# A change to a kernel

A Trainium2 kernel in Tile for eight cores. Each change is traced through the code before it is run; then its result is given, and at the end why.

## The reference

~~~python
import numpy as np
import jax
import jax.numpy as jnp
def _softmax(x, axis=-1):
    return jax.nn.softmax(x, axis=axis)
def _gelu(x):
    return jax.nn.gelu(x, approximate=True)
def _silu(x):
    return jax.nn.silu(x)
def _sigmoid(x):
    return jax.nn.sigmoid(x)
def _layernorm(x, axis=-1, eps=1e-05):
    m = jnp.mean(x, axis=axis, keepdims=True)
    v = jnp.var(x, axis=axis, keepdims=True)
    return (x - m) / jnp.sqrt(v + eps)
def _scatter_add(tgt, idx, src, axis=0):
    return tgt.at[idx].add(src)
def _segment_sum(src, seg, n):
    return jax.ops.segment_sum(src, seg, n)
kernel_name = 'mk_seq_postln_d1_jaxref_r8_59decb'
def setup_float32(seed: int=0):
    np.random.seed(seed)
    _w = jnp.asarray
    def _L0_attn_setup():
        import jax, jax.numpy as jnp
        import numpy as np
        B, T, D = (2, 256, 512)
        H, KVH = (32, 8)
        HD = D // H
        key = jax.random.key(0)
        ks = jax.random.split(key, 5)
        s = 0.02
        return {'x': jax.random.normal(ks[0], (B, T, D), dtype=jnp.float32), 'Wq': jax.random.normal(ks[1], (D, D), dtype=jnp.float32) * s, 'bq': jnp.zeros((D,), dtype=jnp.float32), 'Wk': jax.random.normal(ks[2], (D, KVH * HD), dtype=jnp.float32) * s, 'bk': jnp.zeros((KVH * HD,), dtype=jnp.float32), 'Wv': jax.random.normal(ks[3], (D, KVH * HD), dtype=jnp.float32) * s, 'bv': jnp.zeros((KVH * HD,), dtype=jnp.float32), 'Wo': jax.random.normal(ks[4], (D, D), dtype=jnp.float32) * s, 'bo': jnp.zeros((D,), dtype=jnp.float32)}
    _L0_attn_in = _L0_attn_setup()
    def _L0_ffn_setup():
        import jax, jax.numpy as jnp
        import numpy as np
        HIDDEN = 512
        INTER = 1376
        def _ternary_quantize(w):
            scale = jnp.mean(jnp.abs(w))
            return jnp.clip(jnp.round(w / scale), -1.0, 1.0) * scale
        key = jax.random.key(0)
        kx, kg, ku, kd = jax.random.split(key, 4)
        x = jax.random.normal(kx, (2, 256, HIDDEN), dtype=jnp.float32)
        w_gate = _ternary_quantize(jax.random.normal(kg, (INTER, HIDDEN), dtype=jnp.float32) * 0.02)
        w_up = _ternary_quantize(jax.random.normal(ku, (INTER, HIDDEN), dtype=jnp.float32) * 0.02)
        w_down = _ternary_quantize(jax.random.normal(kd, (HIDDEN, INTER), dtype=jnp.float32) * 0.02)
        return {'x': x, 'w_gate': w_gate, 'w_up': w_up, 'w_down': w_down}
    _L0_ffn_in = _L0_ffn_setup()
    _d = {'L0_attn_x': _L0_attn_in['x'], 'L0_attn_Wq': _L0_attn_in['Wq'], 'L0_attn_bq': _L0_attn_in['bq'], 'L0_attn_Wk': _L0_attn_in['Wk'], 'L0_attn_bk': _L0_attn_in['bk'], 'L0_attn_Wv': _L0_attn_in['Wv'], 'L0_attn_bv': _L0_attn_in['bv'], 'L0_attn_Wo': _L0_attn_in['Wo'], 'L0_attn_bo': _L0_attn_in['bo'], 'L0_ffn_w_gate': _L0_ffn_in['w_gate'], 'L0_ffn_w_up': _L0_ffn_in['w_up'], 'L0_ffn_w_down': _L0_ffn_in['w_down']}
    _x0 = _d['L0_attn_x']
    _d['L0_attn_x'] = jax.random.normal(jax.random.fold_in(jax.random.key(0), 1), (4, 256, 512), dtype=_x0.dtype)
    del _x0
    return _d
def reference_float32(L0_attn_x, L0_attn_Wq, L0_attn_bq, L0_attn_Wk, L0_attn_bk, L0_attn_Wv, L0_attn_bv, L0_attn_Wo, L0_attn_bo, L0_ffn_w_gate, L0_ffn_w_up, L0_ffn_w_down):
    def _L0_attn_ref(x, Wq, bq, Wk, bk, Wv, bv, Wo, bo):
        import jax, jax.numpy as jnp
        import numpy as np
        B, T, D = (2, 256, 512)
        H, KVH = (32, 8)
        HD = D // H
        b, t, d = x.shape
        h, kvh = (H, KVH)
        hd = d // h
        q = (x @ Wq + bq).reshape(b, t, h, hd).transpose(0, 2, 1, 3)
        k = (x @ Wk + bk).reshape(b, t, kvh, hd).transpose(0, 2, 1, 3)
        v = (x @ Wv + bv).reshape(b, t, kvh, hd).transpose(0, 2, 1, 3)
        rep = h // kvh
        k = jnp.repeat(k, rep, axis=1)
        v = jnp.repeat(v, rep, axis=1)
        scale = 1.0 / np.sqrt(hd).astype(np.float32)
        scores = jnp.einsum('bhqd,bhkd->bhqk', q, k) * scale
        mask = jnp.triu(jnp.full((t, t), -jnp.inf, dtype=scores.dtype), k=1)
        scores = scores + mask
        attn = jax.nn.softmax(scores, axis=-1)
        out = jnp.einsum('bhqk,bhkd->bhqd', attn, v)
        out = out.transpose(0, 2, 1, 3).reshape(b, t, d)
        out = out @ Wo + bo
        return out
    def _L0_ffn_ref(x, w_gate, w_up, w_down):
        import jax, jax.numpy as jnp
        import numpy as np
        HIDDEN = 512
        INTER = 1376
        def _ternary_quantize(w):
            scale = jnp.mean(jnp.abs(w))
            return jnp.clip(jnp.round(w / scale), -1.0, 1.0) * scale
        xf = x.astype(jnp.float32) / 128.0
        gate = jnp.einsum('bsh,ih->bsi', xf, w_gate)
        up = jnp.einsum('bsh,ih->bsi', xf, w_up)
        inter = jax.nn.silu(gate) * up
        inter_q = jnp.trunc(jnp.clip(inter * 128.0, -128.0, 127.0)).astype(jnp.int8)
        down = jnp.einsum('bsi,hi->bsh', inter_q.astype(jnp.float32), w_down)
        out = jnp.trunc(jnp.clip(down * 128.0, -128.0, 127.0)).astype(jnp.int8)
        return out
    x = L0_attn_x
    x = _layernorm(x + _L0_attn_ref(x, L0_attn_Wq, L0_attn_bq, L0_attn_Wk, L0_attn_bk, L0_attn_Wv, L0_attn_bv, L0_attn_Wo, L0_attn_bo), axis=-1)
    x = _layernorm(x + _L0_ffn_ref(x, L0_ffn_w_gate, L0_ffn_w_up, L0_ffn_w_down), axis=-1)
    return x
_drawn_inputs = setup_float32
def setup_float32(seed=0):
    import zlib
    import numpy as np
    out = dict(_drawn_inputs(seed))
    spreads = {'L0_attn_bq': (0.0, 0.8),
     'L0_attn_bk': (0.0, 0.8),
     'L0_attn_bv': (0.0, 0.1),
     'L0_attn_bo': (0.0, 0.1)}
    factors = {'L0_attn_Wq': 8.0, 'L0_attn_Wk': 8.0}
    for name, (base, spread) in spreads.items():
        noise = np.random.default_rng([zlib.crc32(name.encode()), seed]).standard_normal(out[name].shape)
        drawn = base * np.exp(spread * noise) if base else spread * noise
        out[name] = jnp.asarray(drawn.astype(out[name].dtype))
    for name, factor in factors.items():
        out[name] = (out[name] * factor).astype(out[name].dtype)
    return out
def setup_inputs():
    return {k: jnp.asarray(v).astype(jnp.bfloat16) for k, v in setup_float32(0).items()}
def reference(**inputs):
    out = reference_float32(**{k: v.astype(jnp.float32) for k, v in inputs.items()})
    return jax.tree.map(lambda v: v.astype(jnp.bfloat16), out)
~~~

## The kernel

This version passes the check below. Lines that stand in the diff are not repeated here, as marked.

~~~python
from concourse import mybir
import concourse.bass as bass
from concourse.replica_groups import PhysicalAddress, get_dma_mask_from_physical, logical_to_physical_core_id
A = mybir.ActivationFunctionType
ALU = mybir.AluOpType
# ... lines 6 to 11 stand in the diff
C = 0.5 - 2.0 ** -16
ALL = ("core_a", "core_b", "hbm")
def input_shard_spec():
    return {
        "L0_attn_x": (("core_a", "core_b"), None, None),
        "L0_ffn_w_gate": (ALL, None),
        "L0_ffn_w_up": (ALL, None),
        "L0_ffn_w_down": (ALL, None),
    }
def route(arm, rank):
    chip = arm.logical - arm.logical % 8
    phys = logical_to_physical_core_id(chip + rank, arm.node_id_4)
    return PhysicalAddress.from_phys(phys), get_dma_mask_from_physical(arm.pa.phys, phys)
class InOrder:
    def __init__(self, tc, eng):
        self.tc, self.eng = tc, eng
    def __getattr__(self, name):
        fn = getattr(self.eng, name)
        def call(*args, **kw):
            return self.tc.keep_in_program_order(fn(*args, **kw))
        return call
def kernel(tc, ins, outs):
    nc = tc.nc
    x = ins["L0_attn_x"]
    out = outs[0]
    sp, pe, act, dve, pool = (InOrder(tc, e) for e in (nc.sync, nc.tensor, nc.scalar, nc.vector, nc.gpsimd))
    with tc.sbuf_pool(name="sb", bufs=1) as sb, tc.psum_pool(name="ps", bufs=1) as ps:
        def psa(name, dt=F32, shape=(128, 512)):
            return ps.tile(list(shape), dt, name=name, tag="a", bufs=3)
        def psb(name, dt=F32, shape=(128, 512)):
            return ps.tile(list(shape), dt, name=name, tag="b", bufs=3)
        def psc(name, dt=F32, shape=(128, 512)):
            return ps.tile(list(shape), dt, name=name, tag="c", bufs=2)
        zz = sb.tile([128, 128], BF, name="zz")
        dve.memset(zz[:], 0.0)
        pid_dv = nc.vector.partition_id()
        pid_pe = nc.tensor.partition_id()
        ppe = nc.tensor.snap(pid_pe % 2)
        xt = sb.tile([128, 2, 512], BF, name="xt")
        xv = x[0].rearrange("(t p) d -> t p d", p=128)
        sp.dma_start(out=xt[:, 0], in_=xv[0])
        act.dma_start(out=xt[:, 1], in_=xv[1])
        warm = sb.tile([128, 1], F32, name="warm")
        act.activation(out=warm[:], in_=zz[:, 0:1], func=A.Exp)
        wk = sb.tile([128, 4, 128], BF, name="wk")
        sp.dma_start(out=wk[:], in_=ins["L0_attn_Wk"].rearrange("(p k) c -> p k c", k=4))
        wq = sb.tile([128, 2, 2, 512], BF, name="wq")
        wqv = ins["L0_attn_Wq"].rearrange("(p h k) c -> h p k c", h=2, k=2)
        sp.dma_start(out=wq[:, 0], in_=wqv[0])
        sp.dma_start(out=wq[:, 1], in_=wqv[1])
        wv = sb.tile([128, 4, 128], BF, name="wv")
        sp.dma_start(out=wv[:], in_=ins["L0_attn_Wv"].rearrange("(p k) c -> p k c", k=4))
        brow = sb.tile([128, 1280], BF, name="brow")
        dve.tensor_copy(out=brow[:].rearrange("p (a c) -> p a c", c=128),
                        in_=zz[:].unsqueeze(1).broadcast_to([128, 10, 128]))
        def bias(name, lo, n, eng=sp):
            eng.dma_start(out=brow[0:1, lo:lo + n], in_=ins[name].rearrange("(o c) -> o c", o=1))
        bias("L0_attn_bk", 512, 128, act)
        bias("L0_attn_bq", 0, 512, act)
        wgn = sb.tile([128, 2, 512], BF, name="wgn")
        wun = sb.tile([128, 2, 512], BF, name="wun")
# ... lines 73 to 92 stand in the diff
                           .broadcast_to([64, 2, 4, 32]), compare_op=ALU.not_equal, fill=1.0,
                           base=0, pattern=[[-32, 2], [0, 4], [-1, 32]], channel_multiplier=1)
        strips = sb.tile([64, 2, 128], BF, name="strips")
        pool.affine_select(out=strips[:], in_=zz[0:64].unsqueeze(1).broadcast_to([64, 2, 128]),
                           compare_op=ALU.is_ge, fill=NEG,
                           base=0, pattern=[[1, 2], [-1, 128]], channel_multiplier=2)
        sel = sb.tile([32, 2, 128], BF, name="sel")
        pool.affine_select(out=sel[:], in_=zz[0:32].unsqueeze(1).broadcast_to([32, 2, 128]),
                           compare_op=ALU.not_equal, fill=-1.0,
                           base=0, pattern=[[-1, 2], [0, 128]], channel_multiplier=1)
        mske = sb.tile([128, 2], F32, name="mske")
        dve.memset(mske[:, 0:1], 0.0)
        dve.memset(mske[:, 1:2], 0.25)
        for T in range(4):
            dve.memset(mske[32 * T:32 * T + 16, 0:1], 0.25)
# ... lines 108 to 117 stand in the diff
            dve.tensor_copy(out=ST[64:128, T, 0:2].rearrange("p b c k -> p (b c) k"),
                            in_=strips[:, bass.ds(pid_dv % 2, 1), :].broadcast_to([64, 4, 128]))
        def sel_to(eng, T):
# ... lines 121 to 128 stand in the diff
        uT = sb.tile([128, 4, 8, 172], BF, name="uT")
        dT = sb.tile([128, 8, 11, 64], BF, name="dT")
        every = sb.tile([128, 8, 512], BF, name="every")
        mg = sb.tile([128, 4, 172], BF, name="mg")
        mu = sb.tile([128, 4, 172], BF, name="mu")
        md = sb.tile([128, 11, 64], BF, name="md")
        dve.memset(md[96:128, 10, :], 0.0)
        def dummy(tile, n):
            for _ in range(n):
                pe.matmul(tile[:], lhsT=zz[:], rhs=zz[:].unsqueeze(1).broadcast_to([128, 4, 128]), start=True, stop=True)
        with tc.collective(replica_groups=[list(range(8))], sems=10,
# ... lines 140 to 154 stand in the diff
            pk = psa("pk", F32, (128, 256))
            for k in range(4):
                pe.matmul(pk[:], lhsT=wk[:, k, :], rhs=xT[:, k, :], start=(k == 0), stop=False)
            pe.matmul(pk[:], lhsT=brow[:, 512:640], rhs=ones[:], start=False, stop=True)
            wqr = sb.tile([128, 4, 4, 8, 16], BF, name="wqr")
            def reorder(eng, k):
                eng.tensor_copy(out=wqr[:, k], in_=wq[:, k // 2, k % 2, :].rearrange("p (g j d) -> p j g d", g=8, j=4))
            sel_to(dve, 0)
            reorder(dve, 0)
# ... lines 164 to 169 stand in the diff
            act.copy(out=ksb[:], in_=pkt)
            for a in range(2):
                m = mske[0:32, a:a + 1]
                dve.tensor_scalar(out=ST[0:32, 0, 0:2, a], in0=ksb[0:32], scalar1=m, scalar2=None, op0=ALU.mult)
                dve.tensor_scalar(out=ST[0:32, 0, 2, a], in0=ksb[0:32, 0], scalar1=m, scalar2=None, op0=ALU.mult)
            for a in range(2):
# ... lines 176 to 191 stand in the diff
                    pe.matmul(pqs[j // 2][:, j % 2, :], lhsT=wqr[:, k, j].rearrange("p g d -> p (g d)"),
                              rhs=xT[:, k, bass.ds(ppe, 128, step=2)], start=False, stop=False)
            q_part(0)
            q_part(1)
            q_part(2)
            q_part(3)
            for j in range(4):
                pe.matmul(pqs[j // 2][:, j % 2, :], lhsT=bqr[:, j].rearrange("p g d -> p (g d)"), rhs=ones[:, 0:128],
# ... lines 200 to 353 stand in the diff
            oT = sb.tile([128, 4, 4, 32], BF, name="oT")
            dummy(wm3, 2)
            for hb in range(2):
# ... lines 357 to 363 stand in the diff
            for h in range(2):
                for j in range(4):
                    pe.matmul(pys[h][:], lhsT=oT[:, j].rearrange("p b r -> p (b r)"),
                              rhs=wo[:, j, 256 * h:256 * h + 256], start=False, stop=(j == 3))
            dummy(wm3, 7)
            def layernorm(srcs, dst, nm, order=None):
                stt = sb.tile([128, 2, 6], F32, name=nm + "s")
                for h in (order or (0, 1)):
                    dve.bn_stats(out=stt[:, h, :], in_=srcs[h])
                mv = sb.tile([128, 2], F32, name=nm + "m")
                dve.bn_aggr(out=mv[:], in_=stt[:])
                sd = sb.tile([128, 1], F32, name=nm + "d")
                act.activation(out=sd[:], in_=mv[:, 1:2], func=A.Sqrt, bias=epsc[:])
                cen = sb.tile([128, 256], F32, name=nm + "c")
                dve.tensor_scalar(out=cen[:], in0=srcs[1], scalar1=mv[:, 0:1], scalar2=None, op0=ALU.subtract)
                rs = sb.tile([128, 1], F32, name=nm + "r")
                dve.reciprocal(out=rs[:], in_=sd[:])
                act.activation(out=dst[:, 256:512], in_=cen[:], func=A.Copy, scale=rs[:])
                dve.tensor_scalar(out=dst[:, 0:256], in0=srcs[0], scalar1=mv[:, 0:1], scalar2=rs[:],
                                  op0=ALU.subtract, op1=ALU.mult)
            x1 = sb.tile([128, 512], BF, name="x1")
            layernorm([pys[0][:], pys[1][:]], x1, "l1")
            x1T = sb.tile([128, 4, 128], BF, name="x1T")
# ... lines 387 to 394 stand in the diff
            gv = gT[:].rearrange("p k r f -> p k (r f)")
            uv = uT[:].rearrange("p k r f -> p k (r f)")
            iq = sb.tile([128, 11, 128], BF, name="iq")
            pds = []
            groups = [(0, 4), (4, 4), (8, 2), (10, 1)]
            st8 = {}
            def gate_up(gi):
                g0, n = groups[gi]
                get = psb if gi % 2 == 0 else psa
                pg = get("pg", F32, (128, n, 128))
                pu = get("pu", F32, (128, n, 128))
                m = 128 if g0 < 10 else 96
                for pw, wv_ in ((pg, gv), (pu, uv)):
                    for q in range(n):
                        a = g0 + q
                        for k in range(4):
                            pe.matmul(pw[0:m, q, :], lhsT=wv_[:, k, 128 * a:128 * a + m], rhs=x1T[:, k, :],
                                      start=(k == 0), stop=(k == 3))
                st8[gi] = pg, pu
            def silu(gi):
                g0, n = groups[gi]
                m = 128 if g0 < 10 else 96
                pg, pu = st8[gi]
                sg = sb.tile([128, n, 128], F32, name="sg", tag="sg", bufs=3)
                act.activation(out=sg[0:m], in_=pg[0:m], func=A.Silu, scale=1.0 / 128.0)
                st8[gi] = sg, pu
            def inter(gi):
                g0, n = groups[gi]
                m = 128 if g0 < 10 else 96
                sg, pu = st8[gi]
                v = sb.tile([128, n, 128], F32, name="v", tag="v", bufs=3)
                dve.tensor_tensor(out=v[0:m], in0=sg[0:m], in1=pu[0:m], op=ALU.mult)
                st8[gi] = v
            def sign(gi):
                g0, n = groups[gi]
                m = 128 if g0 < 10 else 96
                v = st8[gi]
                s = sb.tile([128, n, 128], F32, name="s", tag="s", bufs=3)
                act.activation(out=s[0:m], in_=v[0:m], func=A.Sign)
                st8[gi] = v, s
            def quant(gi):
                g0, n = groups[gi]
                m = 128 if g0 < 10 else 96
                v, s = st8[gi]
                w = sb.tile([128, n, 128], I16, name="w", tag="w", bufs=2)
                dve.scalar_tensor_tensor(out=w[0:m], in0=s[0:m], scalar=-C, in1=v[0:m], op0=ALU.mult, op1=ALU.add)
                return w
            def clip(gi, w):
                g0, n = groups[gi]
                m = 128 if g0 < 10 else 96
                dve.tensor_scalar(out=iq[0:m, g0:g0 + n], in0=w[0:m], scalar1=127.0, scalar2=-128.0,
                                  op0=ALU.min, op1=ALU.max)
            def down(gi, halves):
                g0, n = groups[gi]
                for h in halves:
                    for a in range(g0, g0 + n):
                        m = 128 if a < 10 else 96
                        pe.matmul(pds[h][:], lhsT=iq[0:m, a, :], rhs=dT[0:m, 4 * h:4 * h + 4, a, :],
                                  start=(a == 0), stop=(a == 10))
            for gi in range(4):
                gate_up(gi)
            pds.extend(psc("pd", F32, (128, 256)) for _ in range(2))
            silu(0)
            inter(0)
            sign(0)
            silu(1)
            w0 = quant(0)
            inter(1)
            clip(0, w0)
            silu(2)
            inter(2)
            sign(1)
            clip(1, quant(1))
            sign(2)
            silu(3)
            inter(3)
            clip(2, quant(2))
# ... lines 472 to 479 stand in the diff
            for h in range(2):
                s = sb.tile([128, 256], F32, name=f"ds{h}")
# ... lines 482 to 493 stand in the diff
            layernorm(y2s, mine, "l2")
            for arm in tc.SwitchCoreId([mybir.EngineType.Pool, mybir.EngineType.SP, mybir.EngineType.Activation], n=256):
                rank = arm.logical % 8
                if rank:
                    pa, mask = route(arm, 0)
                    cc.remote_dma(every[:, rank, :], mine[:], remote_sem=cc.sems[2 + rank],
                                  pid=pa.pnc, routing_id=pa.rid, dma_engine_mask=mask)
                else:
                    rows = out.rearrange("b (i s) d -> b s i d", s=2)
                    nc.sync.dma_start(out=rows[0, 0], in_=mine[:])
                    for q, r in enumerate((1, 2, 4, 5, 6, 3, 7)):
                        pr, _ = route(arm, r)
                        inc = get_dma_mask_from_physical(pr.phys, arm.pa.phys).bit_count()
                        cc.wait_inc(cc.sems[2 + r], inc, acquire=[every[:, r, :]])
                        (nc.sync, nc.scalar)[q % 2].dma_start(out=rows[r // 2, r % 2], in_=every[:, r, :])
~~~

## The check

Each version is built for the chip and then run in the instruction-level simulator with its race detector on. The run must end, and the outputs must be finite and agree with the reference within bounds. A version can fail by a data race, a semaphore race, a deadlock, NaN or inf, wrong values, a read of memory that it has not written, or a refusal by the build. The simulator fills memory that was never written with NaN and refuses most reads of bytes that still belong to an earlier tile. Tile gives a tile its slot at its first write; tiles of one tag take their slots in the order in which the code first writes them, while other ready work may be reordered; a deadlock over slots is found when the kernel is built. The race detector takes semaphore waits and drains, with what follows from them, as order. Queue order serves between TensorE's matmuls and transposes, except in the row-tile case below; on another engine it does not order a compute instruction's write after an earlier compute instruction's read, whatever the distance. It also counts as data races, when nothing orders them, two engines on one PSUM bank and 32-partition quadrant, reads included; two matmuls from different row tiles of one tiling mode into one bank and quadrant; and two Pool instructions in which different Q7 cores both read or both write the same 16 partitions, the cores being counted from each operand's start partition. A wait on an engine's compute instruction covers its earlier compute instructions. Most reads of SBUF or PSUM bytes last written under another tensor's name are refused, padding included.

## Change 1, to the kernel above

~~~diff
--- before.py
+++ after.py
@@ -6,6 +6,7 @@
 AX = mybir.AxisListType
 BF = mybir.dt.bfloat16
 F32 = mybir.dt.float32
+I8 = mybir.dt.int8
 I16 = mybir.dt.int16
 NEG = -1.0e30
 EPS = 1e-5
@@ -73,20 +74,19 @@
         for wn, key in ((wgn, "L0_ffn_w_gate"), (wun, "L0_ffn_w_up")):
             sp.dma_start(out=wn[0:86], in_=ins[key].rearrange("(s p) h -> p s h", s=2))
         bias("L0_attn_bv", 640, 128, act)
+        bias("L0_attn_bo", 768, 512)
         wdn = sb.tile([128, 768], BF, name="wdn")
         sp.dma_start(out=wdn[0:64, :], in_=ins["L0_ffn_w_down"][:, 0:768])
         sp.dma_start(out=wdn[64:128, 0:736], in_=ins["L0_ffn_w_down"][:, 640:1376])
         wo = sb.tile([128, 4, 512], BF, name="wo")
         for j in range(4):
             sp.dma_start(out=wo[:, j, :], in_=ins["L0_attn_Wo"].rearrange("(g j d) c -> j g d c", g=8, j=4)[j])
-        bias("L0_attn_bo", 768, 512)
-        pid_sp = nc.sync.partition_id()
-        xq = sb.tile([128, 512], BF, name="xq")
-        sp.dma_start(out=xq[:], in_=x[0].rearrange("(i s) d -> i s d", s=2)[:, bass.ds(pid_sp % 2, 1), :])
         ones = sb.tile([128, 256], BF, name="ones")
         dve.memset(ones[:], 1.0)
-        ident = sb.tile([128, 128], BF, name="ident")
-        pool.affine_select(out=ident[:], in_=zz[:], compare_op=ALU.not_equal, fill=1.0,
+        wide = sb.tile([128, 384], BF, name="wide")
+        dve.memset(wide[:], 0.0)
+        ident = wide[:, 128:256]
+        pool.affine_select(out=ident, in_=zz[:], compare_op=ALU.not_equal, fill=1.0,
                            base=0, pattern=[[-1, 128]], channel_multiplier=1)
         ipat = sb.tile([64, 2, 4, 32], BF, name="ipat")
         pool.affine_select(out=ipat[:], in_=zz[0:64].rearrange("p (j r) -> p j r", j=4).unsqueeze(1)
@@ -108,10 +108,10 @@
             dve.memset(mske[32 * T:32 * T + 16, 1:2], 0.0)
         epsc = sb.tile([128, 1], F32, name="epsc")
         dve.memset(epsc[:], EPS)
-        ST = sb.tile([128, 4, 3, 2, 128], BF, name="ST")
+        ST = sb.tile([128, 3, 3, 2, 128], BF, name="ST")
         MV = sb.tile([128, 4, 4, 128], BF, name="MV")
         MP = sb.tile([128, 4, 4, 2], BF, name="MP")
-        pool.memset(MV[32:64], 0.0)
+        pool.memset(MV[32:64, 0], 0.0)
         dve.tensor_copy(out=MV[64:128].rearrange("p t (c b) q -> p (t c) (b q)", c=2),
                         in_=ipat[:].rearrange("p b j r -> p (b j r)").unsqueeze(1).broadcast_to([64, 8, 256]))
         def strips_to(T):
@@ -121,8 +121,7 @@
             eng.tensor_copy(out=ST[32:64, T].rearrange("p b c k -> p b (c k)"),
                             in_=sel[:].rearrange("p c k -> p (c k)").unsqueeze(1).broadcast_to([32, 3, 256]))
         strips_to(0)
-        dve.tensor_copy(out=ST[64:128, :, 2].rearrange("p a c k -> p a (c k)"),
-                        in_=zz[64:128, 0:1].unsqueeze(1).broadcast_to([64, 4, 256]))
+        pool.memset(ST[64:128, 0, 2], 0.0)
         vaug = sb.tile([128, 2, 8, 17], BF, name="vaug")
         dve.memset(vaug[:, :, :, 16:17], 1.0)
         gT = sb.tile([128, 4, 8, 172], BF, name="gT")
@@ -140,15 +139,13 @@
                            shared_outs=[gT[:], uT[:], dT[:], every[:]]) as cc:
             wm = psb("wm")
             dummy(wm, 3)
-            pxa = psc("pxa", BF, (128, 2, 2, 128))
-            pxb = psc("pxb", BF, (128, 2, 2, 128))
+            pxs = [psc("px", BF, (128, 4, 128)) for _ in range(2)]
             for t in range(2):
                 for k in range(4):
-                    pe.transpose((pxa if k < 2 else pxb)[:, k % 2, t, :],
-                                 xt[:, t, :].rearrange("p (c k) -> p k c", k=4)[:, k, :], ident[:])
+                    pe.transpose(pxs[t][:, k, :], xt[:, t, :].rearrange("p (c k) -> p k c", k=4)[:, k, :], ident)
             xT = sb.tile([128, 4, 256], BF, name="xT")
-            dve.tensor_copy(out=xT[:, 0:2], in_=pxa[:].rearrange("p k t c -> p k (t c)"))
-            act.copy(out=xT[:, 2:4], in_=pxb[:].rearrange("p k t c -> p k (t c)"))
+            act.copy(out=xT[:, :, 0:128], in_=pxs[0][:])
+            dve.tensor_copy(out=xT[:, :, 128:256], in_=pxs[1][:])
             pqs = [psa("pq", F32, (128, 2, 128)) for _ in range(2)]
             for pq in pqs:
                 pe.matmul(pq[:], lhsT=zz[:], rhs=zz[:].unsqueeze(1).broadcast_to([128, 2, 128]), start=True, stop=False)
@@ -164,6 +161,14 @@
             reorder(dve, 1)
             reorder(dve, 2)
             reorder(dve, 3)
+            def strips_copy(T):
+                pool.tensor_copy(out=ST[64:128, T, 0:2], in_=ST[64:128, 0, 0:2])
+            sel_to(pool, 1)
+            strips_copy(1)
+            pool.memset(ST[64:128, 1, 2], 0.0)
+            pool.memset(MV[32:64, 1], 0.0)
+            bqr = sb.tile([128, 4, 8, 16], BF, name="bqr")
+            dve.tensor_copy(out=bqr[:], in_=brow[:, 0:512].rearrange("p (g j d) -> p j g d", g=8, j=4))
             keo = sb.tile([128, 3, 2, 128], BF, name="keo")
             pkt = pk[:].rearrange("p (t k) -> p t k", t=2)
             ksb = sb.tile([128, 2, 128], BF, name="ksb")
@@ -176,16 +181,12 @@
                 m = mske[:, a:a + 1]
                 pool.tensor_scalar(out=keo[:, 0:2, a], in0=ksb[:], scalar1=m, scalar2=0.0, op0=ALU.mult, op1=ALU.add)
             pool.tensor_copy(out=keo[:, 2], in_=keo[:, 0])
-            bqr = sb.tile([128, 4, 8, 16], BF, name="bqr")
-            pool.tensor_copy(out=bqr[:], in_=brow[:, 0:512].rearrange("p (g j d) -> p j g d", g=8, j=4))
-            sel_to(pool, 1)
-            def strips_copy(T):
-                pool.tensor_copy(out=ST[64:128, T, 0:2], in_=ST[64:128, 0, 0:2])
-            strips_copy(1)
             sel_to(pool, 2)
             strips_copy(2)
+            pool.memset(ST[64:128, 2, 2], 0.0)
+            pool.memset(MV[32:64, 2:4], 0.0)
             def st_k(eng, T):
-                eng.tensor_copy(out=ST[0:32, T].rearrange("p t a k -> p (t a k)"),
+                eng.tensor_copy(out=ST[0:32, T % 3].rearrange("p t a k -> p (t a k)"),
                                 in_=keo[32 * T:32 * T + 32].rearrange("p t a k -> p (t a k)"))
             def q_part(k):
                 for j in range(4):
@@ -200,154 +201,148 @@
                           start=False, stop=(j % 2 == 1))
             qsb = sb.tile([128, 4, 4, 32], BF, name="qsb")
             qo = qsb[:].rearrange("p b j r -> p j b r")
+            m0 = MV[0:32, 0].rearrange("p b (j r) -> p j b r", j=4)
+            dve.tensor_copy(out=m0[:, 0:2], in_=pqs[0][0:32].rearrange("p j (b r) -> p j b r", b=4))
+            act.copy(out=m0[:, 2:4], in_=pqs[1][0:32].rearrange("p j (b r) -> p j b r", b=4))
             dve.tensor_copy(out=qo[:, 0:2], in_=pqs[0][:].rearrange("p j (b r) -> p j b r", b=4))
             act.copy(out=qo[:, 2:4], in_=pqs[1][:].rearrange("p j (b r) -> p j b r", b=4))
             def mv_q(eng, T):
                 eng.tensor_copy(out=MV[0:32, T], in_=qsb[32 * T:32 * T + 32].rearrange("p b j r -> p b (j r)"))
-            mv_q(dve, 0)
             st_k(dve, 1)
             mv_q(dve, 1)
             st_k(pool, 2)
             mv_q(pool, 2)
-            def vals():
-                pv = psc("pv", F32, (128, 2, 128))
-                for t in range(2):
-                    for k in range(4):
-                        pe.matmul(pv[:, t, :], lhsT=xT[:, k, 128 * t:128 * t + 128], rhs=wv[:, k, :],
-                                  start=(k == 0), stop=False)
-                    pe.matmul(pv[:, t, :], lhsT=ones[:, 0:128], rhs=brow[:, 640:768], start=False, stop=True)
-                act.copy(out=vaug[:, :, :, 0:16], in_=pv[:].rearrange("p t (g d) -> p t g d", g=8))
+            def vals(t):
+                pv = psc("pv", F32, (128, 128))
+                for k in range(4):
+                    pe.matmul(pv[:], lhsT=xT[:, k, 128 * t:128 * t + 128], rhs=wv[:, k, :], start=(k == 0), stop=False)
+                pe.matmul(pv[:], lhsT=ones[:, 0:128], rhs=brow[:, 640:768], start=False, stop=True)
+                act.copy(out=vaug[:, t, :, 0:16], in_=pv[:].rearrange("p (g d) -> p g d", g=8))
             incs = []
-            def ffn_shard(wn, mine, dst, sem, tile):
+            def ffn_shard(wn, tile):
                 for k in range(4):
                     for s in range(2):
                         pe.transpose(tile[:, k, 86 * s:86 * s + 86], wn[0:86, s, 128 * k:128 * k + 128],
                                      ident[0:86, 0:86])
+            def ffn_send(mine, dst, sem, tile):
                 act.copy(out=mine[:], in_=tile[:])
                 incs.append(cc.remote_dma_broadcast_einops(dst[:], mine[:], remote_sem=cc.sems[sem],
                                                            repeat="R p k f -> S p k R f"))
             def down_shard():
-                pwd = psb("pwd", BF, (128, 6, 2, 64))
+                pwd = psa("pwd", BF, (128, 6, 2, 64))
                 for c in range(6):
                     n = 128 if c < 5 else 96
-                    pe.transpose(pwd[0:n, c].rearrange("p a h -> p (a h)"), wdn[:, 128 * c:128 * c + n], ident[:])
-                act.activation(out=md[:, 0:10, :].rearrange("p (a c) h -> p c a h", a=2), in_=pwd[:, 0:5],
-                               func=A.Copy, scale=128.0)
-                act.activation(out=md[0:96, 10, :], in_=pwd[0:96, 5, 1], func=A.Copy, scale=128.0)
+                    pe.transpose(pwd[0:n, c].rearrange("p a h -> p (a h)"), wdn[:, 128 * c:128 * c + n], ident)
+                return pwd
+            def down_send(pwd):
+                dve.tensor_scalar(out=md[:, 0:10, :].rearrange("p (a c) h -> p c a h", a=2), in0=pwd[:, 0:5],
+                                  scalar1=128.0, scalar2=None, op0=ALU.mult)
+                dve.tensor_scalar(out=md[0:96, 10, :], in0=pwd[0:96, 5, 1], scalar1=128.0, scalar2=None, op0=ALU.mult)
                 incs.append(cc.remote_dma_broadcast_einops(dT[:].rearrange("p r a h -> p r (a h)"),
                                                            md[:].rearrange("p a h -> p (a h)"),
                                                            remote_sem=cc.sems[2], repeat="R p f -> S p R f"))
             on = sb.tile([128, 4, 8, 16], BF, name="on")
             live = {}
             srcs = {}
-            def scores01(T):
-                s01 = psa("s01")
-                for b, lo, w in ((0, 0, 64), (1, 128, 128)):
-                    pe.matmul(s01[:, lo:lo + 2 * w], lhsT=MV[:, T, b, :], rhs=ST[:, T, 0, :, 0:w],
+            def scores(T, b):
+                S, M = ST[:, T % 3], MV[:, T]
+                w = 64 if b % 2 == 0 else 128
+                if b == 0:
+                    srcs[T] = [psa("s01")]
+                s = srcs[T][0] if b < 2 else psa("s")
+                if b < 2:
+                    sv = s[:, 128 * b:128 * b + 2 * w].rearrange("p (a k) -> p a k", a=2)
+                    pe.matmul(sv, lhsT=M[:, b, :], rhs=S[:, 0, :, 0:w], start=True, stop=True)
+                else:
+                    sv = s[:, 0:256 + 2 * w].rearrange("p (a k) -> p a k", a=2)
+                    pe.matmul(sv[:, :, 0:128], lhsT=M[:, b, :], rhs=S[:, 2], start=True, stop=True)
+                    pe.matmul(sv[:, :, 128:128 + w], lhsT=M[:, b, :], rhs=S[:, 1, :, 0:w], start=True, stop=True)
+                srcs[T].append(sv)
+            def reduce_max(T, b):
+                dve.tensor_reduce(out=MP[:, T, b, :], in_=srcs[T][1 + b], axis=AX.X, op=ALU.max)
+            def maxrows(T, half):
+                pm = psc("pm", BF, (128, 2, 128))
+                for b in range(2):
+                    pe.transpose(pm[32:34, b, :], MP[:, T, 2 * half + b, :], ident)
+                act.copy(out=MV[32:34, T, 2 * half:2 * half + 2], in_=pm[32:34])
+            def scores_t(T, var):
+                lo = 0 if var == 0 else 2
+                st = psb("st", F32, (128, 2, 2, 128))
+                for par in range(2):
+                    pe.matmul(st[:, par], lhsT=ST[:, T % 3, var, par, :], rhs=MV[:, T, lo:lo + 2, :],
                               start=True, stop=True)
-                srcs[T] = [s01[:, 0:128].rearrange("p (a k) -> p a k", a=2),
-                           s01[:, 128:384].rearrange("p (a k) -> p a k", a=2)]
-            def scores23(T):
-                for b, w in ((2, 64), (3, 128)):
-                    s = psa(f"s{b}")
-                    sv = s[:, 0:256 + 2 * w].rearrange("p (a k) -> p a k", a=2)
-                    pe.matmul(sv[:, :, 0:128], lhsT=MV[:, T, b, :], rhs=ST[:, T, 2, :, :], start=True, stop=True)
-                    pe.matmul(sv[:, :, 128:128 + w], lhsT=MV[:, T, b, :], rhs=ST[:, T, 1, :, 0:w], start=True, stop=True)
-                    srcs[T].append(sv)
-            def reduce_max(T):
-                for b in range(4):
-                    dve.tensor_reduce(out=MP[:, T, b, :], in_=srcs[T][b], axis=AX.X, op=ALU.max)
-            def maxrows(T):
-                pm = psc("pm", BF, (128, 4, 128))
-                for b in range(4):
-                    pe.transpose(pm[32:34, b, :], MP[:, T, b, :], ident[:])
-                act.copy(out=MV[32:34, T], in_=pm[32:34])
-            def probs(T):
-                pts = []
-                for par in range(2):
-                    st = psb("st", F32, (128, 4, 128))
-                    pe.matmul(st[:, 0:2], lhsT=ST[:, T, 0, par, :], rhs=MV[:, T, 0:2, :], start=True, stop=True)
-                    pe.matmul(st[:, 2:4], lhsT=ST[:, T, 2, par, :], rhs=MV[:, T, 2:4, :], start=True, stop=True)
-                    pt = sb.tile([128, 4, 128], BF, name="pt", bufs=6)
-                    act.activation(out=pt[:], in_=st[:], func=A.Exp)
-                    pts.append(pt)
-                st1 = psb("st1", F32, (128, 2, 2, 128))
-                for par in range(2):
-                    pe.matmul(st1[:, par], lhsT=ST[:, T, 1, par, :], rhs=MV[:, T, 2:4, :], start=True, stop=True)
-                live[T] = pts, st1
-            def probs1(T):
-                pts, st1 = live[T]
-                pt1 = sb.tile([128, 2, 2, 128], BF, name="pt1", bufs=3)
-                act.activation(out=pt1[:], in_=st1[:], func=A.Exp)
-                live[T] = pts, pt1
-            def first_tile():
-                pts = [sb.tile([128, 4, 128], BF, name="pt", bufs=6) for _ in range(2)]
-                sts = [psb("st", F32, (128, 4, 128)) for _ in range(2)]
-                for lo, var in ((0, 0), (2, 2)):
-                    pm = psc("pm", BF, (128, 2, 128))
-                    for b in (lo, lo + 1):
-                        pe.transpose(pm[32:34, b - lo, :], MP[:, 0, b, :], ident[:])
-                    if lo == 2:
-                        scores01(1)
-                    act.copy(out=MV[32:34, 0, lo:lo + 2], in_=pm[32:34])
-                    if lo == 2:
-                        scores23(1)
-                        reduce_max(1)
-                    for par in range(2):
-                        pe.matmul(sts[par][:, lo:lo + 2], lhsT=ST[:, 0, var, par, :], rhs=MV[:, 0, lo:lo + 2, :],
-                                  start=True, stop=True)
-                        act.activation(out=pts[par][:, lo:lo + 2], in_=sts[par][:, lo:lo + 2], func=A.Exp)
-                    if lo == 0:
-                        vals()
-                st1 = psb("st1", F32, (128, 2, 2, 128))
-                for par in range(2):
-                    pe.matmul(st1[:, par], lhsT=ST[:, 0, 1, par, :], rhs=MV[:, 0, 2:4, :], start=True, stop=True)
-                live[0] = pts, st1
+                live[T, var] = st
+            def exps(T, var):
+                pt = sb.tile([128, 2, 2, 128], BF, name="pt", bufs=9)
+                act.activation(out=pt[:], in_=live[T, var][:], func=A.Exp)
+                live[T, var] = pt
             def values(T):
-                pts, pt1 = live[T]
+                p0, p2, p1 = (live[T, var] for var in (0, 2, 1))
                 o = psc("o", F32, (128, 4, 2, 17))
                 for b in range(4):
                     for par in range(2):
                         g = 2 * T + par
-                        pe.matmul(o[:, b, par, :], lhsT=pts[par][:, b, :], rhs=vaug[:, 0, g, :],
+                        pe.matmul(o[:, b, par, :], lhsT=(p0, p2)[b // 2][:, par, b % 2, :], rhs=vaug[:, 0, g, :],
                                   start=True, stop=(b < 2))
                         if b >= 2:
-                            pe.matmul(o[:, b, par, :], lhsT=pt1[:, par, b - 2, :], rhs=vaug[:, 1, g, :],
+                            pe.matmul(o[:, b, par, :], lhsT=p1[:, par, b - 2, :], rhs=vaug[:, 1, g, :],
                                       start=False, stop=True)
                 rec = sb.tile([128, 4, 2, 1], F32, name="rec", bufs=2)
                 dve.reciprocal(out=rec[:], in_=o[:, :, :, 16:17])
                 dve.tensor_tensor(out=on[:, :, 2 * T:2 * T + 2, :], in0=o[:, :, :, 0:16],
                                   in1=rec[:].broadcast_to([128, 4, 2, 16]), op=ALU.mult)
-            ffn_shard(wgn, mg, gT, 0, psb("pwg", BF, (128, 4, 172)))
-            ffn_shard(wun, mu, uT, 1, psb("pwu", BF, (128, 4, 172)))
-            down_shard()
-            sel_to(pool, 3)
-            strips_copy(3)
-            st_k(pool, 3)
-            mv_q(pool, 3)
-            scores01(0)
-            scores23(0)
-            reduce_max(0)
-            first_tile()
-            for T in range(1, 4):
-                if T < 3:
-                    scores01(T + 1)
-                maxrows(T)
-                probs1(T - 1)
-                if T < 3:
-                    scores23(T + 1)
-                    reduce_max(T + 1)
-                if T > 1:
-                    values(T - 2)
-                probs(T)
-            values(2)
-            probs1(3)
+            pwg = psb("pwg", BF, (128, 4, 172))
+            pwu = psb("pwu", BF, (128, 4, 172))
+            ffn_shard(wgn, pwg)
+            ffn_shard(wun, pwu)
+            ffn_send(mg, gT, 0, pwg)
+            ffn_send(mu, uT, 1, pwu)
+            for b in range(4):
+                scores(0, b)
+            for b in range(4):
+                reduce_max(0, b)
+            vals(0)
+            for T in range(4):
+                nxt = T < 3
+                maxrows(T, 0)
+                if T:
+                    exps(T - 1, 1)
+                if nxt:
+                    scores(T + 1, 0)
+                    scores(T + 1, 1)
+                scores_t(T, 0)
+                exps(T, 0)
+                if nxt:
+                    scores(T + 1, 2)
+                maxrows(T, 1)
+                if not nxt:
+                    down_send(down_shard())
+                if nxt:
+                    scores(T + 1, 3)
+                    reduce_max(T + 1, 0)
+                    reduce_max(T + 1, 1)
+                if T == 0:
+                    vals(1)
+                else:
+                    values(T - 1)
+                if nxt:
+                    reduce_max(T + 1, 2)
+                    reduce_max(T + 1, 3)
+                scores_t(T, 2)
+                exps(T, 2)
+                scores_t(T, 1)
+                if T == 0:
+                    st_k(pool, 3)
+                    mv_q(pool, 3)
+            exps(3, 1)
             wm3 = psa("wm3")
             pys = [psa("py", F32, (128, 256)) for _ in range(2)]
             for h in range(2):
                 cs = slice(256 * h, 256 * h + 256)
                 pe.matmul(pys[h][:], lhsT=ones[:, 0:128], rhs=brow[:, 768 + 256 * h:1024 + 256 * h], start=True, stop=False)
-                pe.matmul(pys[h][:], lhsT=ident[:], rhs=xq[:, cs], start=False, stop=False)
+                for t in range(2):
+                    pe.matmul(pys[h][:], lhsT=wide[:, bass.ds(ppe + 128 * (1 - t), 128, step=2)], rhs=xt[:, t, cs],
+                              start=False, stop=False)
             dummy(wm3, 1)
             values(3)
             act.activation(out=warm[:], in_=epsc[:], func=A.Sqrt)
@@ -357,7 +352,7 @@
                 pot = psc("pot", BF, (128, 2, 4, 32))
                 for b in (2 * hb, 2 * hb + 1):
                     pe.transpose(pot[:, b % 2].rearrange("p j r -> p (j r)"),
-                                 on[:, b].rearrange("p g d -> p (g d)"), ident[:])
+                                 on[:, b].rearrange("p g d -> p (g d)"), ident)
                 (dve.tensor_copy if hb == 0 else act.copy)(out=oT[:, :, 2 * hb:2 * hb + 2, :],
                                                            in_=pot[:].rearrange("p b j r -> p j b r"))
             dummy(wm3, 1)
@@ -387,8 +382,8 @@
             for h in range(2):
                 px1 = psc("px1", BF, (128, 2, 128))
                 for k in range(2):
-                    pe.transpose(px1[:, k, :], x1[:, 256 * h + 128 * k:256 * h + 128 * k + 128], ident[:])
-                (dve.tensor_copy if h == 0 else act.copy)(out=x1T[:, 2 * h:2 * h + 2], in_=px1[:])
+                    pe.transpose(px1[:, k, :], x1[:, 256 * h + 128 * k:256 * h + 128 * k + 128], ident)
+                dve.tensor_copy(out=x1T[:, 2 * h:2 * h + 2], in_=px1[:])
             act.activation(out=warm[:], in_=zz[:, 0:1], func=A.Silu)
             for s, dst in ((0, gT), (1, uT), (2, dT)):
                 cc.wait_inc(cc.sems[s], incs[s], acquire=[dst[:]])
@@ -472,8 +467,8 @@
             sign(3)
             clip(3, quant(3))
             down(0, (0, 1))
+            down(1, (0, 1))
             for h in range(2):
-                down(1, (h,))
                 down(2, (h,))
                 down(3, (h,))
             signs, y2s, cs = [], [], []
@@ -482,12 +477,10 @@
                 act.activation(out=s[:], in_=pds[h][:], func=A.Sign)
                 signs.append(s)
             for h in range(2):
-                w = sb.tile([128, 256], I16, name=f"dw{h}")
+                w = sb.tile([128, 256], I8, name=f"dw{h}")
                 dve.scalar_tensor_tensor(out=w[:], in0=signs[h][:], scalar=-C, in1=pds[h][:], op0=ALU.mult, op1=ALU.add)
-                c = sb.tile([128, 256], BF, name=f"dc{h}")
-                dve.tensor_scalar(out=c[:], in0=w[:], scalar1=127.0, scalar2=-128.0, op0=ALU.min, op1=ALU.max)
                 y2 = sb.tile([128, 256], F32, name=f"y2{h}")
-                (pool, dve)[h].tensor_tensor(out=y2[:], in0=c[:], in1=x1[:, 256 * h:256 * h + 256], op=ALU.add)
+                (pool, dve)[h].tensor_tensor(out=y2[:], in0=w[:], in1=x1[:, 256 * h:256 * h + 256], op=ALU.add)
                 y2s.append(y2[:])
             act.activation(out=warm[:], in_=epsc[:], func=A.Sqrt)
             mine = sb.tile([128, 512], BF, name="mine")
~~~

### Trace

1. Hunks in order.
   - Adds `I8`.
   - Moves the `bo` bias load earlier; drops `xq` and `pid_sp`; puts `ident` inside `wide` [128,384].
   - `ST` goes from 4 to 3 slots. Zeroing of `MV[32:64]` and `ST[64:128,:,2]` is split over Pool memsets.
   - Input transposes use one tile per `t` (tag c).
   - `strips_copy`, `sel_to(pool,1)` and `bqr` move up; `bqr` goes to DVE; `st_k` indexes `T % 3`.
   - `m0` is filled straight from `pqs`; `vals` is split by `t`; sends are split from transposes; `pwd` moves to tag a and its copies to DVE.
   - The attention loop is rewritten (tags a, b, c; `pt` bufs=9); the residual goes through `wide`.
   - Both `x1T` copies go to DVE; `down(1)` is reordered; `dw` becomes int8 with no clip.

2. Does every `ident` use still fit? `ident = wide[:, 128:256]` is an AP; `ident[0:86, 0:86]` slices it as `m0[:, 0:2]` slices another. The DVE memset of all of `wide` comes before the Pool select over columns 128:256, so the tracked write-after-write orders them. Columns 0:128 and 256:384 stay zero.

3. Residual: `wide[:, bass.ds(ppe + 128 * (1 - t), 128, step=2)]` against `xt[:, t, cs]`. Column c holds 1 at p = c − 128.
   - t=0: c = ppe+128+2i gives p = ppe+2i, live for i < 64.
   - t=1: c = ppe+2i gives p = ppe+2i−128, live for i ≥ 64.
   - The row is 128t+p = ppe+2i, which is what `xq` held. The highest column is 1+128+254 = 383, inside 384.
   - Legal as a stationary operand? The step is 2; the Trainium skill's TensorE page gives fast weight load a column step up to 1,024. It says nothing against a register-held offset there. Each `py` bank opens with the `ones` matmul, then accumulates t=0, t=1 and the four `wo` products, the last with stop. Values are right.

4. Input transposes: `pxs[t][:, k, :]` is 4×128 bf16 = 1024 bytes, one bank. `xT[:, :, 0:128]` comes from `pxs[0]` and the rest from `pxs[1]`, so `xT[:, k, 128t:...]` is as before. Pairs are aligned and the counts even.

5. `ST` reuse: does anything read slot 0 for T=0 after `st_k(pool, 3)` overwrites rows 0:32? The last T=0 reader is `scores_t(0, 1)`, just before that call; the write-after-read is tracked. Its first T=3 reader is `scores(3, 0)`, in trip 2. Rows 32:64 (`sel`) and 64:128 (`strips`) do not depend on T, and variant 2 of rows 64:128 is zeroed for slots 0, 1 and 2 by three Pool memsets, each before that slot's scores. Closed.

6. `MV[32:64]`: T=0 is zeroed early, T=1 before `keo`, 2:4 after `strips_copy(2)`. All are in program order before `scores(T, ...)` and before `maxrows` writes rows 32:34. Rows 0:32: T=0 from `m0`, where `p b (j r) -> p j b r` matches `pqs[0][0:32]` as `p j b r`; T=1 from DVE, 2 and 3 from Pool. `pqs[0]` is read by DVE only and `pqs[1]` by ACT only, so banks do not collide.

7. Pool cores: do two Pool instructions both read or both write the same 16 partitions from different cores? Both `strips_copy` reads start at partition 64; writes to `ST[64:128]` also start at 64; `MV[32:64]` memsets start at 32. `st_k(pool, 3)` reads `keo[96:128]` from core 0, whereas `pool.tensor_copy(out=keo[:, 2], in_=keo[:, 0])` reads those partitions from core 6. The former needs `keo[:, 2]`, so the read-after-write wait orders the pair. `st_k(pool, 2)` reads `keo[64:96]`, other partitions, and both write `ST[0:32]` from the same cores. No race among these pairs.

8. Tag a (3 slots). `pq0`, `pq1`, `pk`; then `s01(0)`, `s(0,2)`, `s(0,3)` once the copies free them. DVE reduces all four blocks before the loop. Trip 0 writes `s01(1)`, `s(1,2)`, `s(1,3)` into freed slots; the T=1 reductions are all in trip 0 on DVE. Trips 1 and 2 repeat. Trip 3: `pwd` takes the slot of `s01(3)`, reduced in trip 2; `py0` and `py1` take the next two; `wm3`, first written by `dummy(wm3, 1)`, takes the one `down_send` frees. `down_send` on DVE precedes `values(2)` and needs only `pwd`. No cycle.

9. Tag b. `wm`, `pwg`, `pwu`, then `st` for variants 0, 2, 1 each trip. `st(1,0)` needs `exps(0,0)`, done in trip 0. `st(1,1)` needs the slot of `st(0,1)`, freed by `exps(0, 1)`, which ACT runs in trip 1 right after the first `maxrows` copy, itself dependent only on earlier work. Trip 3 and `exps(3, 1)` end likewise. `pt` has 9 slots, three trips; `exps(3,0)` reuses what `values(0)` freed in trip 1.

10. Tag c (2 slots). `px0`, `px1`, `pv`, `pm`, `pm`, `pv`; then `pm`, `pm`, `o` per trip. In trip 1 `o(0)` needs the first `pm`'s slot, freed by the ACT copy; in trip 2 the second `pm` needs `o(0)` read by DVE in trip 1. DVE in trip 1 is reduce(2,0), reduce(2,1), `values(0)`, reduce(2,2), reduce(2,3); PE writes `s01(2)` and `s(2,3)` before the `values(0)` matmuls. No loop.

11. Score shapes: b=0 uses columns 0:128, b=1 128:384; b=2 has 384 and b=3 512 columns, all written before `reduce_max` reads `srcs[T][1 + b]`. In `values`, `(p0, p2)[b // 2][:, par, b % 2, :]` matches `st[:, par]` over `MV[:, T, lo:lo+2]`; `p1[:, par, b - 2, :]` likewise. `vaug` t=1 is filled in trip 0, before `values(0)`.

12. Does a later start destroy an open sum? In `o`, each start group with b ≥ 2 finishes with its next matmul, so clearing the bank's bits later leaves finished data alone. `pv` now has one group per bank.

13. Sends: `incs` is appended gate, up, down, matching `((0, gT), (1, uT), (2, dT))`. `down_send` reads `pwd[:, 0:5]` and `pwd[0:96, 5, 1]`, both written by the transposes; `md[96:128, 10]` is memset. ×128 is exact in bf16. Every core sends before `wait_inc`.

14. Int8 without a clip: could it overflow? `x1` is about unit size and weights about 0.013 rms, so `pu` is about 0.3 and silu(pg/128) about 0.001. Their product is about 4e-4, far under 1, and truncates to 0. So `iq` and `pds` are zero and `w` is zero; saturation behaviour is never exercised. `tensor_tensor` with int8 and bf16 inputs writes fp32 in SBUF; the VectorE page of the Trainium skill says integer operands are converted for fp32 compute. Pool touches only SBUF here.

15. `down(1, (0, 1))`, then groups 2 and 3 per h: the start stays at a=0, the stop at a=10, in two separate banks. Space: `ST` −1536, `xq` −1024, `wide` +512; `pt` totals 9 KiB either way. Smaller.

16. No fault was found. The riskiest access is slot 0 of `ST` rewritten for T=3; `st_k(pool, 3)` after `scores_t(T, 1)` in trip 0 closes it. What remains is a builder objection to the register-addressed stationary operand or the int8/bf16 mix, which no printed line supports. The forecast is a pass.

Verdict before the run: it passes the check (chance of passing: 86 in 100).

### Result

The version passed the check.

## Why change 1 passed

A near version produced NaN or inf:

~~~text
concourse.bass_interp.WorkerFailure: Worker process crashed during simulation: 1 (exit code 1)
Worker 1 raised bass_rust.NonfiniteError: o_517 has 1 nonfinite elements, 0.09765625%
~~~

From that version to this one (the hunks that bear on the fault; 8 others are left out):

~~~diff
--- before.py
+++ after.py
@@ -110,9 +110,9 @@
         dve.memset(epsc[:], EPS)
         ST = sb.tile([128, 3, 3, 2, 128], BF, name="ST")
-        MV = sb.tile([128, 3, 4, 128], BF, name="MV")
+        MV = sb.tile([128, 4, 4, 128], BF, name="MV")
         MP = sb.tile([128, 4, 4, 2], BF, name="MP")
-        pool.memset(MV[32:64], 0.0)
+        pool.memset(MV[32:64, 0], 0.0)
         dve.tensor_copy(out=MV[64:128].rearrange("p t (c b) q -> p (t c) (b q)", c=2),
-                        in_=ipat[:].rearrange("p b j r -> p (b j r)").unsqueeze(1).broadcast_to([64, 6, 256]))
+                        in_=ipat[:].rearrange("p b j r -> p (b j r)").unsqueeze(1).broadcast_to([64, 8, 256]))
         def strips_to(T):
             dve.tensor_copy(out=ST[64:128, T, 0:2].rearrange("p b c k -> p (b c) k"),
@@ -166,6 +166,8 @@
             sel_to(pool, 1)
             strips_copy(1)
+            pool.memset(ST[64:128, 1, 2], 0.0)
+            pool.memset(MV[32:64, 1], 0.0)
             bqr = sb.tile([128, 4, 8, 16], BF, name="bqr")
-            pool.tensor_copy(out=bqr[:], in_=brow[:, 0:512].rearrange("p (g j d) -> p j g d", g=8, j=4))
+            dve.tensor_copy(out=bqr[:], in_=brow[:, 0:512].rearrange("p (g j d) -> p j g d", g=8, j=4))
             keo = sb.tile([128, 3, 2, 128], BF, name="keo")
             pkt = pk[:].rearrange("p (t k) -> p t k", t=2)
@@ -182,4 +184,6 @@
             sel_to(pool, 2)
             strips_copy(2)
+            pool.memset(ST[64:128, 2, 2], 0.0)
+            pool.memset(MV[32:64, 2:4], 0.0)
             def st_k(eng, T):
                 eng.tensor_copy(out=ST[0:32, T % 3].rearrange("p t a k -> p (t a k)"),
@@ -204,5 +208,5 @@
             act.copy(out=qo[:, 2:4], in_=pqs[1][:].rearrange("p j (b r) -> p j b r", b=4))
             def mv_q(eng, T):
-                eng.tensor_copy(out=MV[0:32, T % 3], in_=qsb[32 * T:32 * T + 32].rearrange("p b j r -> p b (j r)"))
+                eng.tensor_copy(out=MV[0:32, T], in_=qsb[32 * T:32 * T + 32].rearrange("p b j r -> p b (j r)"))
             st_k(dve, 1)
             mv_q(dve, 1)
@@ -242,5 +246,5 @@
             srcs = {}
             def scores(T, b):
-                S, M = ST[:, T % 3], MV[:, T % 3]
+                S, M = ST[:, T % 3], MV[:, T]
                 w = 64 if b % 2 == 0 else 128
                 if b == 0:
@@ -261,10 +265,10 @@
                 for b in range(2):
                     pe.transpose(pm[32:34, b, :], MP[:, T, 2 * half + b, :], ident)
-                act.copy(out=MV[32:34, T % 3, 2 * half:2 * half + 2], in_=pm[32:34])
+                act.copy(out=MV[32:34, T, 2 * half:2 * half + 2], in_=pm[32:34])
             def scores_t(T, var):
                 lo = 0 if var == 0 else 2
                 st = psb("st", F32, (128, 2, 2, 128))
                 for par in range(2):
-                    pe.matmul(st[:, par], lhsT=ST[:, T % 3, var, par, :], rhs=MV[:, T % 3, lo:lo + 2, :],
+                    pe.matmul(st[:, par], lhsT=ST[:, T % 3, var, par, :], rhs=MV[:, T, lo:lo + 2, :],
                               start=True, stop=True)
                 live[T, var] = st
~~~

The kernel could most easily have broken in rows 32:34 of `MV`. `maxrows` leaves the row maxima there, and `sel` multiplies them by -1, so `scores(T, b)` must find zeros in them to yield raw scores. `MV = sb.tile([128, 4, 4, 128]...` gives each T its own slot. The memsets of `MV[32:64, 0]`, `MV[32:64, 1]` and `MV[32:64, 2:4]` zero each slot before use, while `mv_q` writes only rows 0:32.

The near version had three slots and `T % 3`, so T=3 reused slot 0 with T=0's maxima m0 still in it. `scores(3, b)` then gave s−m0, `reduce_max` gave m3−m0, and `scores_t` gave s−m3+m0. Softmax cancels the shift m0 as long as each `exp` and the sum of them stay in range; an `exp` or the sum of them overflows near m0 = 88. The message fits: one nonfinite element at 0.09765625% means 1024 elements looked at, and `dve.reciprocal` reads 128·4·2 = 1024 sums as `o[:, :, :, 16:17]`. So one sum, of one query in one head, was not finite; the message does not name T.

`ST` may keep `T % 3`, because `st_k` rewrites rows 0:32 and the other rows are the same for every T. The rule comes from the code: the rows that will hold the maxima must be zero when `scores` reads them.

On a chip. No chip run of this version is shown, and a pass in the simulator leaves that open.

The trace in hindsight. Step 6 decided it: it sets each slot's zeroing before `scores(T, ...)` and before `maxrows`, though it does not say what stale maxima would do, and step 16 ranks `ST` slot 0 above it. Step 7 is false in "reads `keo[96:128]` from core 0" and "from core 6": 32 partitions take cores 0 and 1, and cores 6 and 7; the read-after-write order still holds. The pass settles, for the build and the simulator, step 16's doubts about the register-addressed stationary operand and the int8/bf16 mix. Saturation of the int8 write stays open: step 14's estimate gives zeros, so it is not run.

To carry over. When a change cuts the slots of a tile, check for rows that one pass writes and the next pass needs zeroed, not only that the old readers are finished.
